# Placement of the next chunk's transpose and row-turn matmuls inside the tensor engine's step, with the row-store wait

A Trainium2 kernel in raw Bass, reviewed for correctness before it was run.

## The reference

~~~python
import numpy as np
import jax
import jax.numpy as jnp
def _softmax(x, axis=-1):
    return jax.nn.softmax(x, axis=axis)
def _gelu(x):
    return jax.nn.gelu(x, approximate=True)
def _silu(x):
    return jax.nn.silu(x)
def _sigmoid(x):
    return jax.nn.sigmoid(x)
def _layernorm(x, axis=-1, eps=1e-05):
    m = jnp.mean(x, axis=axis, keepdims=True)
    v = jnp.var(x, axis=axis, keepdims=True)
    return (x - m) / jnp.sqrt(v + eps)
def _scatter_add(tgt, idx, src, axis=0):
    return tgt.at[idx].add(src)
def _segment_sum(src, seg, n):
    return jax.ops.segment_sum(src, seg, n)
kernel_name = 'mk_dlrm_tower_d1_rec_r8_845043'
def setup_inputs(seed: int=0):
    np.random.seed(seed)
    _w = jnp.asarray
    def _rec_inputs():
        import jax
        import jax.numpy as jnp
        _tk = jax.random.key(seed)
        dense_ctx = jax.random.normal(jax.random.fold_in(_tk, 190), (512, 16), jnp.float32)
        ids = jnp.stack([jax.random.randint(jax.random.fold_in(_tk, 200 + f), (512,), 0, v, jnp.int32) for f, v in enumerate([1000, 1000, 1250, 1000, 1000, 125000, 125000, 1000, 1000, 125000, 12500, 125000, 1250, 1000, 12500, 1000, 1250, 125000, 12500, 125000, 1000, 1000, 1000, 1000, 1000, 1000, 1000, 125000, 1000, 12500, 1250, 1000, 125000, 1000, 1250, 125000, 12500, 1250, 1250])], axis=1)
        tbl_0 = 0.05 * jax.random.normal(jax.random.fold_in(_tk, 500 + 0), (1000, 16), jnp.float32)
        tbl_1 = 0.05 * jax.random.normal(jax.random.fold_in(_tk, 500 + 1), (1000, 16), jnp.float32)
        tbl_2 = 0.05 * jax.random.normal(jax.random.fold_in(_tk, 500 + 2), (1250, 16), jnp.float32)
        tbl_3 = 0.05 * jax.random.normal(jax.random.fold_in(_tk, 500 + 3), (1000, 16), jnp.float32)
        tbl_4 = 0.05 * jax.random.normal(jax.random.fold_in(_tk, 500 + 4), (1000, 16), jnp.float32)
        tbl_5 = 0.05 * jax.random.normal(jax.random.fold_in(_tk, 500 + 5), (125000, 16), jnp.float32)
        tbl_6 = 0.05 * jax.random.normal(jax.random.fold_in(_tk, 500 + 6), (125000, 16), jnp.float32)
        tbl_7 = 0.05 * jax.random.normal(jax.random.fold_in(_tk, 500 + 7), (1000, 16), jnp.float32)
        tbl_8 = 0.05 * jax.random.normal(jax.random.fold_in(_tk, 500 + 8), (1000, 16), jnp.float32)
        tbl_9 = 0.05 * jax.random.normal(jax.random.fold_in(_tk, 500 + 9), (125000, 16), jnp.float32)
        tbl_10 = 0.05 * jax.random.normal(jax.random.fold_in(_tk, 500 + 10), (12500, 16), jnp.float32)
        tbl_11 = 0.05 * jax.random.normal(jax.random.fold_in(_tk, 500 + 11), (125000, 16), jnp.float32)
        tbl_12 = 0.05 * jax.random.normal(jax.random.fold_in(_tk, 500 + 12), (1250, 16), jnp.float32)
        tbl_13 = 0.05 * jax.random.normal(jax.random.fold_in(_tk, 500 + 13), (1000, 16), jnp.float32)
        tbl_14 = 0.05 * jax.random.normal(jax.random.fold_in(_tk, 500 + 14), (12500, 16), jnp.float32)
        tbl_15 = 0.05 * jax.random.normal(jax.random.fold_in(_tk, 500 + 15), (1000, 16), jnp.float32)
        tbl_16 = 0.05 * jax.random.normal(jax.random.fold_in(_tk, 500 + 16), (1250, 16), jnp.float32)
        tbl_17 = 0.05 * jax.random.normal(jax.random.fold_in(_tk, 500 + 17), (125000, 16), jnp.float32)
        tbl_18 = 0.05 * jax.random.normal(jax.random.fold_in(_tk, 500 + 18), (12500, 16), jnp.float32)
        tbl_19 = 0.05 * jax.random.normal(jax.random.fold_in(_tk, 500 + 19), (125000, 16), jnp.float32)
        tbl_20 = 0.05 * jax.random.normal(jax.random.fold_in(_tk, 500 + 20), (1000, 16), jnp.float32)
        tbl_21 = 0.05 * jax.random.normal(jax.random.fold_in(_tk, 500 + 21), (1000, 16), jnp.float32)
        tbl_22 = 0.05 * jax.random.normal(jax.random.fold_in(_tk, 500 + 22), (1000, 16), jnp.float32)
        tbl_23 = 0.05 * jax.random.normal(jax.random.fold_in(_tk, 500 + 23), (1000, 16), jnp.float32)
        tbl_24 = 0.05 * jax.random.normal(jax.random.fold_in(_tk, 500 + 24), (1000, 16), jnp.float32)
        tbl_25 = 0.05 * jax.random.normal(jax.random.fold_in(_tk, 500 + 25), (1000, 16), jnp.float32)
        tbl_26 = 0.05 * jax.random.normal(jax.random.fold_in(_tk, 500 + 26), (1000, 16), jnp.float32)
        tbl_27 = 0.05 * jax.random.normal(jax.random.fold_in(_tk, 500 + 27), (125000, 16), jnp.float32)
        tbl_28 = 0.05 * jax.random.normal(jax.random.fold_in(_tk, 500 + 28), (1000, 16), jnp.float32)
        tbl_29 = 0.05 * jax.random.normal(jax.random.fold_in(_tk, 500 + 29), (12500, 16), jnp.float32)
        tbl_30 = 0.05 * jax.random.normal(jax.random.fold_in(_tk, 500 + 30), (1250, 16), jnp.float32)
        tbl_31 = 0.05 * jax.random.normal(jax.random.fold_in(_tk, 500 + 31), (1000, 16), jnp.float32)
        tbl_32 = 0.05 * jax.random.normal(jax.random.fold_in(_tk, 500 + 32), (125000, 16), jnp.float32)
        tbl_33 = 0.05 * jax.random.normal(jax.random.fold_in(_tk, 500 + 33), (1000, 16), jnp.float32)
        tbl_34 = 0.05 * jax.random.normal(jax.random.fold_in(_tk, 500 + 34), (1250, 16), jnp.float32)
        tbl_35 = 0.05 * jax.random.normal(jax.random.fold_in(_tk, 500 + 35), (125000, 16), jnp.float32)
        tbl_36 = 0.05 * jax.random.normal(jax.random.fold_in(_tk, 500 + 36), (12500, 16), jnp.float32)
        tbl_37 = 0.05 * jax.random.normal(jax.random.fold_in(_tk, 500 + 37), (1250, 16), jnp.float32)
        tbl_38 = 0.05 * jax.random.normal(jax.random.fold_in(_tk, 500 + 38), (1250, 16), jnp.float32)
        _rk = jax.random.fold_in(_tk, 7)
        W_top1 = 0.0693375 * jax.random.normal(jax.random.fold_in(_tk, 801), (208, 512), jnp.float32)
        W_top2 = 0.0441942 * jax.random.normal(jax.random.fold_in(_tk, 802), (512, 256), jnp.float32)
        W_top3 = 0.0625 * jax.random.normal(jax.random.fold_in(_tk, 803), (256, 1), jnp.float32)
        b_top1 = jnp.zeros((512,), jnp.float32)
        b_top2 = jnp.zeros((256,), jnp.float32)
        return (dense_ctx, ids, tbl_0, tbl_1, tbl_2, tbl_3, tbl_4, tbl_5, tbl_6, tbl_7, tbl_8, tbl_9, tbl_10, tbl_11, tbl_12, tbl_13, tbl_14, tbl_15, tbl_16, tbl_17, tbl_18, tbl_19, tbl_20, tbl_21, tbl_22, tbl_23, tbl_24, tbl_25, tbl_26, tbl_27, tbl_28, tbl_29, tbl_30, tbl_31, tbl_32, tbl_33, tbl_34, tbl_35, tbl_36, tbl_37, tbl_38, W_top1, b_top1, W_top2, b_top2, W_top3)
    dense_ctx, ids, tbl_0, tbl_1, tbl_2, tbl_3, tbl_4, tbl_5, tbl_6, tbl_7, tbl_8, tbl_9, tbl_10, tbl_11, tbl_12, tbl_13, tbl_14, tbl_15, tbl_16, tbl_17, tbl_18, tbl_19, tbl_20, tbl_21, tbl_22, tbl_23, tbl_24, tbl_25, tbl_26, tbl_27, tbl_28, tbl_29, tbl_30, tbl_31, tbl_32, tbl_33, tbl_34, tbl_35, tbl_36, tbl_37, tbl_38, W_top1, b_top1, W_top2, b_top2, W_top3 = _rec_inputs()
    def _L0_rec_setup():
        import jax, jax.numpy as jnp
        import numpy as np
        key = jax.random.key(seed)
        k1, k2, k3 = jax.random.split(key, 3)
        B, F0, D = (1024, 39, 16)
        L = 128
        hash_x = jax.random.normal(k1, (B, F0, D), dtype=jnp.float32)
        W0 = jax.random.normal(k2, (F0 * F0, L), dtype=jnp.float32) * 0.05
        W1 = jax.random.normal(k3, (F0 * (L // 2), L), dtype=jnp.float32) * 0.05
        return {'hash_x': hash_x, 'W0': W0, 'W1': W1}
    _L0_rec_all = _L0_rec_setup()
    _L0_rec_in = {k: v for k, v in _L0_rec_all.items() if k in ('W0', 'W1')}
    del _L0_rec_all
    return {'dense_ctx': dense_ctx, 'ids': ids, 'tbl_0': tbl_0, 'tbl_1': tbl_1, 'tbl_2': tbl_2, 'tbl_3': tbl_3, 'tbl_4': tbl_4, 'tbl_5': tbl_5, 'tbl_6': tbl_6, 'tbl_7': tbl_7, 'tbl_8': tbl_8, 'tbl_9': tbl_9, 'tbl_10': tbl_10, 'tbl_11': tbl_11, 'tbl_12': tbl_12, 'tbl_13': tbl_13, 'tbl_14': tbl_14, 'tbl_15': tbl_15, 'tbl_16': tbl_16, 'tbl_17': tbl_17, 'tbl_18': tbl_18, 'tbl_19': tbl_19, 'tbl_20': tbl_20, 'tbl_21': tbl_21, 'tbl_22': tbl_22, 'tbl_23': tbl_23, 'tbl_24': tbl_24, 'tbl_25': tbl_25, 'tbl_26': tbl_26, 'tbl_27': tbl_27, 'tbl_28': tbl_28, 'tbl_29': tbl_29, 'tbl_30': tbl_30, 'tbl_31': tbl_31, 'tbl_32': tbl_32, 'tbl_33': tbl_33, 'tbl_34': tbl_34, 'tbl_35': tbl_35, 'tbl_36': tbl_36, 'tbl_37': tbl_37, 'tbl_38': tbl_38, 'W_top1': W_top1, 'b_top1': b_top1, 'W_top2': W_top2, 'b_top2': b_top2, 'W_top3': W_top3, 'L0_rec_W0': _L0_rec_in['W0'], 'L0_rec_W1': _L0_rec_in['W1']}
def reference(dense_ctx, ids, tbl_0, tbl_1, tbl_2, tbl_3, tbl_4, tbl_5, tbl_6, tbl_7, tbl_8, tbl_9, tbl_10, tbl_11, tbl_12, tbl_13, tbl_14, tbl_15, tbl_16, tbl_17, tbl_18, tbl_19, tbl_20, tbl_21, tbl_22, tbl_23, tbl_24, tbl_25, tbl_26, tbl_27, tbl_28, tbl_29, tbl_30, tbl_31, tbl_32, tbl_33, tbl_34, tbl_35, tbl_36, tbl_37, tbl_38, W_top1, b_top1, W_top2, b_top2, W_top3, L0_rec_W0, L0_rec_W1):
    import jax
    import jax.numpy as jnp
    def _L0_rec_ref(hash_x, W0, W1):
        import jax, jax.numpy as jnp
        import numpy as np
        x0 = hash_x
        B, F0, D = x0.shape
        L = W0.shape[1]
        z0 = jnp.einsum('bid,bjd->bdij', x0, x0).reshape(B, D, F0 * F0)
        cur0 = jax.nn.relu(jnp.einsum('bdk,kl->bld', z0, W0))
        next_h, direct0 = jnp.split(cur0, 2, axis=1)
        Fk = next_h.shape[1]
        z1 = jnp.einsum('bid,bjd->bdij', x0, next_h).reshape(B, D, F0 * Fk)
        cur1 = jax.nn.relu(jnp.einsum('bdk,kl->bld', z1, W1))
        result = jnp.concatenate([direct0, cur1], axis=1)
        return jnp.sum(result, axis=-1)
    e = jnp.stack([tbl_0[ids[:, 0]], tbl_1[ids[:, 1]], tbl_2[ids[:, 2]], tbl_3[ids[:, 3]], tbl_4[ids[:, 4]], tbl_5[ids[:, 5]], tbl_6[ids[:, 6]], tbl_7[ids[:, 7]], tbl_8[ids[:, 8]], tbl_9[ids[:, 9]], tbl_10[ids[:, 10]], tbl_11[ids[:, 11]], tbl_12[ids[:, 12]], tbl_13[ids[:, 13]], tbl_14[ids[:, 14]], tbl_15[ids[:, 15]], tbl_16[ids[:, 16]], tbl_17[ids[:, 17]], tbl_18[ids[:, 18]], tbl_19[ids[:, 19]], tbl_20[ids[:, 20]], tbl_21[ids[:, 21]], tbl_22[ids[:, 22]], tbl_23[ids[:, 23]], tbl_24[ids[:, 24]], tbl_25[ids[:, 25]], tbl_26[ids[:, 26]], tbl_27[ids[:, 27]], tbl_28[ids[:, 28]], tbl_29[ids[:, 29]], tbl_30[ids[:, 30]], tbl_31[ids[:, 31]], tbl_32[ids[:, 32]], tbl_33[ids[:, 33]], tbl_34[ids[:, 34]], tbl_35[ids[:, 35]], tbl_36[ids[:, 36]], tbl_37[ids[:, 37]], tbl_38[ids[:, 38]]], axis=1)
    z = _L0_rec_ref(e, L0_rec_W0, L0_rec_W1)
    z = z.reshape(z.shape[0], -1)
    h = jnp.concatenate([z, dense_ctx], axis=1)
    h = jnp.maximum(h @ W_top1 + b_top1, 0.0)
    h = jnp.maximum(h @ W_top2 + b_top2, 0.0)
    y = h @ W_top3
    return y
_drawn_inputs = setup_inputs
def setup_inputs(seed=0):
    import zlib
    import numpy as np
    out = dict(_drawn_inputs(seed))
    spreads = {'b_top1': (0.0, 0.8), 'b_top2': (0.0, 0.453)}
    factors = {'tbl_0': 8.0,
     'tbl_1': 8.0,
     'tbl_2': 8.0,
     'tbl_3': 8.0,
     'tbl_4': 8.0,
     'tbl_5': 8.0,
     'tbl_6': 8.0,
     'tbl_7': 8.0,
     'tbl_8': 8.0,
     'tbl_9': 8.0,
     'tbl_10': 8.0,
     'tbl_11': 8.0,
     'tbl_12': 8.0,
     'tbl_13': 8.0,
     'tbl_14': 8.0,
     'tbl_15': 8.0,
     'tbl_16': 8.0,
     'tbl_17': 8.0,
     'tbl_18': 8.0,
     'tbl_19': 8.0,
     'tbl_20': 8.0,
     'tbl_21': 8.0,
     'tbl_22': 8.0,
     'tbl_23': 8.0,
     'tbl_24': 8.0,
     'tbl_25': 8.0,
     'tbl_26': 8.0,
     'tbl_27': 8.0,
     'tbl_28': 8.0,
     'tbl_29': 8.0,
     'tbl_30': 8.0,
     'tbl_31': 8.0,
     'tbl_32': 8.0,
     'tbl_33': 8.0,
     'tbl_34': 8.0,
     'tbl_35': 8.0,
     'tbl_36': 8.0,
     'tbl_37': 8.0,
     'tbl_38': 8.0,
     'L0_rec_W1': 8.0}
    for name, (base, spread) in spreads.items():
        noise = np.random.default_rng([zlib.crc32(name.encode()), seed]).standard_normal(out[name].shape)
        drawn = base * np.exp(spread * noise) if base else spread * noise
        out[name] = jnp.asarray(drawn.astype(out[name].dtype))
    for name, factor in factors.items():
        out[name] = (out[name] * factor).astype(out[name].dtype)
    return out
~~~

## The kernel before

This version passed the check below.

~~~python
from contextlib import ExitStack
import numpy as np
import concourse.bass as bass
from concourse import mybir
ALU = mybir.AluOpType
ACT = mybir.ActivationFunctionType
F32 = mybir.dt.float32
BF16 = mybir.dt.bfloat16
I32 = mybir.dt.int32
AX_X = mybir.AxisListType.X
P = 128
R = 64
F = 39
D = 16
B = 512
NF1 = 64
L = 128
PARTS = 3
U = -(-F // 2)
XP = 2 * PARTS * U
XR = 3 * F
BT = B // R
DC = 8
NC = DC * R
Q = D // DC
CH = BT * Q
SHIFTS = F // 2 + 1
T0 = -(-SHIFTS // 3)
T1 = -(-F // 2)
K0 = [F * sum(g + T0 * r < SHIFTS for r in range(3)) for g in range(T0)]
K1 = [NF1 * min(2, F - 2 * t) for t in range(T1)]
RING = 4
ROWS = XR + T0 - 1
STORES = -(-ROWS // F)
UNROLL = 4
SLOTS = UNROLL
GROUP = 4
PER = T0 + T1
GROUPS = T1 // GROUP
H1, H2 = 512, 256
M1, M2 = H1 // P, H2 // P
DENSE = 16
T_AT = 1
TURN_AT = T0
CUR1_SUM_AT, DIRECT_SUM_AT = 3, T0 + 3
H1_AT, H2_AT, Y_AT, H1_DIRECT_AT = 12, 16, 21, 24
LOOPS = (CH - 2) // UNROLL
PART_COLS = [(0, B - R), (B - R, B)]
FIRST_PAIRS = 16
assert T1 % GROUP == 0 and SHIFTS > 2 * T0
def turned(p):
    return (p % F - T0 * (p // F)) % F
def spread_matrix():
    cols = [[turned(p) for p in range(XR)]]
    cols += [[(p + g) % F for p in range(K0[g])] for g in range(T0)]
    m = np.zeros((2, PARTS, U, 1 + T0, 2, 2, P), np.float32)
    for c, picks in enumerate(cols):
        for p, f in enumerate(picks):
            for d in range(2):
                m[d, :, f // 2, c, d, f % 2, p] = 1.0
    return m.reshape(XP, 1 + T0, 4, P)
def tower(nc, ids, table_starts, dense_t, table, spread_c, ident_c, w0a, w0b, w1, wt1, b1, wt2, b2, wt3, out):
    with ExitStack() as ctx:
        def sb(name, shape, dt=F32):
            return ctx.enter_context(nc.sbuf_tensor(name, shape, dt))
        def bank(name):
            return ctx.enter_context(nc.psum_tensor(name, [P, NC], F32))
        def sem(name):
            return ctx.enter_context(nc.semaphore(name))
        ids_sb = sb("ids_sb", [P, BT * U], I32)
        starts_sb = sb("starts_sb", [P, BT * U], I32)
        rows_sb = sb("rows_sb", [P, BT * U], I32)
        spread = sb("spread", [XP, 1 + T0, 4, P], BF16)
        ident = sb("ident", [P, P], BF16)
        w0_ij = sb("w0_ij", [XR, T0, L])
        w0_ji = sb("w0_ji", [XR, T0, L])
        w0_sum = sb("w0_sum", [XR, T0, L])
        w1_sb = sb("w1_sb", [P, T1, L])
        wt1_a = sb("wt1_a", [P, H1])
        wt1_b = sb("wt1_b", [P, H1])
        wt2_sb = sb("wt2_sb", [P, M1, H2])
        wt3_sb = sb("wt3_sb", [P, M2])
        b1_sb = sb("b1_sb", [P, M1])
        b2_sb = sb("b2_sb", [P, M2])
        e = sb("e", [P, BT, U * D])
        rest = sb("rest", [P, D, U])
        x_rows = nc.dram_tensor("x_rows", [SLOTS, ROWS, NC], F32, kind="Internal").ap()
        parts = sb("parts", [P, BT * D, PARTS, U], BF16)
        xp = sb("xp", [XP, 2, NC], BF16)
        x_turned = sb("x_turned", [XR, 2, NC])
        opnd0 = sb("opnd0", [XR, T0, NC])
        opnd1 = sb("opnd1", [P, T1 + GROUP, NC])
        hh = sb("hh", [P, 2, NC])
        prod = sb("prod", [P, RING, NC])
        direct = sb("direct", [P, NC])
        cur1 = sb("cur1", [P, NC])
        direct_q = sb("direct_q", [P, CH, R])
        cur1_q = sb("cur1_q", [P, CH, R])
        zin_a = sb("zin_a", [P, B])
        zin_b = sb("zin_b", [P, B])
        h1_sb = sb("h1_sb", [P, M1, B])
        h2_sb = sb("h2_sb", [P, M2, B])
        y_sb = sb("y_sb", [1, B])
        ring = [bank(f"ring{r}") for r in range(RING)]
        acc0 = bank("acc0")
        acc1 = bank("acc1")
        xt_ps = bank("xt_ps")
        turned_ps = bank("turned_ps")
        h2_ps = [xt_ps, turned_ps]
        ids_in = sem("ids_in")
        spread_in = sem("spread_in")
        ident_in = sem("ident_in")
        w0_in = sem("w0_in")
        w1_in = sem("w1_in")
        mlp_in = sem("mlp_in")
        gathered = [sem(f"gathered{t}") for t in range(BT)]
        gathered_first = sem("gathered_first")
        rows_ready = sem("rows_ready")
        split_step = sem("split_step")
        split_first = sem("split_first")
        split_done = sem("split_done")
        x_stored = sem("x_stored")
        opnd0_in = sem("opnd0_in")
        opnd1_in = [sem(f"opnd1_in{g}") for g in range(GROUPS + 1)]
        zeroed = sem("zeroed")
        w0_ready = sem("w0_ready")
        transposed = sem("transposed")
        xp_ready = sem("xp_ready")
        turned_mm = sem("turned_mm")
        turned_ready = sem("turned_ready")
        spread_done = sem("spread_done")
        prod_ready = sem("prod_ready")
        contracted = sem("contracted")
        h_ready = sem("h_ready")
        cur1_ready = sem("cur1_ready")
        direct_summed = sem("direct_summed")
        cur1_summed = sem("cur1_summed")
        zin_a_ready = sem("zin_a_ready")
        zin_b_ready = sem("zin_b_ready")
        h1_mm = sem("h1_mm")
        h1_ready = sem("h1_ready")
        h2_mm = sem("h2_mm")
        h2_ready = sem("h2_ready")
        y_mm = sem("y_mm")
        y_ready = sem("y_ready")
        stored = sem("stored")
        block = ctx.enter_context(nc.Block())
        FIRST, LAST = (0, -1), (0, CH - 1)
        def chunk(c, more=0):
            return c[0] * UNROLL + (c[1] + more)
        def at(c, where):
            return isinstance(c[0], int) and c == where
        def made(c, k):
            if at(c, FIRST):
                return k
            return c[0] * (UNROLL * PER) + (T0 + c[1] * PER + k - (T0 if at(c, LAST) else 0))
        def place1(parity, t):
            return T1 + t if t < GROUP and parity % 2 else t
        def products(c):
            return range(T0) if at(c, FIRST) else range(T0, PER) if at(c, LAST) else range(PER)
        def split(ops, engine, t, u0, u1, done, before):
            x = e[:, t, u0 * D:u1 * D].rearrange("p (u d) -> p d u", d=D)
            high, middle, low = (parts[:, t * D:(t + 1) * D, k, u0:u1] for k in range(PARTS))
            left = rest[:, :, u0:u1]
            ops.tensor_copy(high, x).then_inc(done, 1)
            engine.wait_ge(done, before + 1)
            ops.tensor_tensor(left, x, high, ALU.subtract).then_inc(done, 1)
            engine.wait_ge(done, before + 2)
            ops.tensor_copy(middle, left).then_inc(done, 1)
            engine.wait_ge(done, before + 3)
            return ops.tensor_tensor(low, left, middle, ALU.subtract)
        def run_steps(engine, step):
            step((0, 0), (0, 1))
            with engine.Fori(0, LOOPS) as i:
                for r in range(1, 1 + UNROLL):
                    step((i, r), (i, r + 1))
            for c in range(1 + LOOPS * UNROLL, CH):
                step((0, c), (0, c + 1) if c + 1 < CH else None)
        def known_after(c, n):
            return not isinstance(c[0], int) or c[1] + n < CH
        @block.sync
        def _(sp):
            sp.dma_start(ids_sb[:, :], ids).then_inc(ids_in, 16)
            sp.dma_start(starts_sb[:, :], table_starts).then_inc(ids_in, 16)
            sp.dma_start(ident[:, :], ident_c).then_inc(ident_in, 16)
            sp.dma_start(spread[:, :, :, :], spread_c).then_inc(spread_in, 16)
            def store(c, more):
                sp.wait_ge(turned_ready, chunk(c, more + 1))
                rows = x_rows[(c[1] + more) % SLOTS]
                for r in range(0, ROWS, F):
                    n = min(F, ROWS - r)
                    sp.dma_start(rows[r:r + n, :], x_turned[0:n, (c[1] + more) % 2, :]
                                 ).then_inc(x_stored, 16)
            def load0(c, more):
                sp.wait_ge(x_stored, STORES * 16 * chunk(c, more + 1))
                rows = x_rows[(c[1] + more) % SLOTS]
                shifted = bass.AP(rows.tensor, rows.offset, [[NC, XR], [NC, T0], [1, NC]])
                sp.dma_start(opnd0[:, :, :], shifted).then_inc(opnd0_in, 16)
            def load1(c, g):
                rows = x_rows[(c[1] + 1) % SLOTS][0:F + 1, :].rearrange("(t h) n -> h t n", h=2)
                for half in range(2):
                    last = min((g + 1) * GROUP, (F - half + 1) // 2) - 1
                    first, end = place1(c[1] + 1, g * GROUP), place1(c[1] + 1, last) + 1
                    sp.dma_start(opnd1[half * NF1:(half + 1) * NF1, first:end, :],
                                 rows[half, g * GROUP:last + 1, :].partition_broadcast(NF1)
                                 ).then_inc(opnd1_in[first // GROUP], 16)
            def step(c, following):
                if known_after(c, 1):
                    load1(c, 0)
                if known_after(c, 2):
                    store(c, 2)
                    load0(c, 2)
                if known_after(c, 1):
                    for g in range(1, GROUPS):
                        sp.wait_ge(prod_ready, made(c, T0 + GROUP * (g + 1)))
                        load1(c, g)
            store(FIRST, 1)
            store(FIRST, 2)
            load0(FIRST, 2)
            for g in range(GROUPS):
                load1(FIRST, g)
            run_steps(sp, step)
            sp.wait_ge(y_ready, len(PART_COLS))
            sp.dma_start(out, y_sb[:, :]).then_inc(stored, 16)
            sp.wait_ge(stored, 16)
        MLP_IN = 8 * 16
        @block.gpsimd
        def _(pool):
            def gather(t):
                for u in range(U):
                    n = R if 2 * u + 1 == F else P
                    at_u = t * U + u
                    pool.indirect_dma_start(
                        out=e[0:n, t, u * D:(u + 1) * D], out_offset=None, in_=table,
                        in_offset=bass.IndirectOffsetOnAxis(ap=rows_sb[0:n, at_u:at_u + 1], axis=0),
                    ).then_inc(gathered_first if t == 0 and u < FIRST_PAIRS else gathered[t], 16)
            pool.wait_ge(ids_in, 32)
            nc.gpsimd.tensor_tensor(rows_sb[:, :], ids_sb[:, :], starts_sb[:, :],
                                    ALU.add).then_inc(rows_ready, 1)
            pool.wait_ge(rows_ready, 1)
            gather(0)
            for t in range(1, BT):
                gather(t)
                pool.wait_ge(gathered[t], 16 * U)
                pool.wait_ge(split_done, t)
                split(nc.gpsimd, pool, t, 0, U, split_step, 3 * (t - 1)).then_inc(split_done, 1)
        @block.tensor
        def _(pe):
            def transpose(c, more):
                n = chunk(c, more)
                pe.wait_ge(split_done, c[0] * (UNROLL // Q) + ((c[1] + more) // Q + 1))
                if not at(c, FIRST) or more != 1:
                    pe.wait_ge(xp_ready, n)
                for j in range(DC // 2):
                    lhs = parts[:, bass.ds(n * DC + 2 * j, 2), :, :].rearrange("p d k u -> p (d k u)")
                    last = nc.tensor.matmul(xt_ps[0:XP, j * P:(j + 1) * P], lhs, ident[:, :],
                                            start=True, stop=True)
                last.then_inc(transposed, 1)
            def pick(to, m, which, slot):
                for d in range(2):
                    for parity in range(2):
                        cols = xp[:, slot, :].rearrange("k (j o b) -> k j o b", o=2, b=R)
                        last = nc.tensor.matmul(
                            to[0:m, :].rearrange("m (j o b) -> m j o b", o=2, b=R)[:, :, d, :],
                            spread[:, which, 2 * d + parity, 0:m], cols[:, :, parity, :],
                            start=(parity == 0), stop=(parity == 1))
                return last
            def turn(c, more):
                pe.wait_ge(xp_ready, chunk(c, more + 1))
                if not at(c, FIRST) or more != 1:
                    pe.wait_ge(turned_ready, chunk(c, more))
                pick(turned_ps, XR, 0, (c[1] + more) % 2).then_inc(turned_mm, 1)
            def spread_first(k):
                pick(ring[k % RING], K0[k], k + 1, 0).then_inc(spread_done, 1)
            def contract(c, k):
                if k == 0 and not at(c, FIRST):
                    pe.wait_ge(h_ready, chunk(c, 1))
                if k == T0 and not at(c, (0, 0)):
                    pe.wait_ge(cur1_ready, chunk(c))
                pe.wait_ge(prod_ready, made(c, k + 1))
                z = prod[:, (k + 1) % RING, :]
                if k < T0:
                    ins = nc.tensor.matmul(acc0[:, :], w0_sum[0:K0[k], k, :], z[0:K0[k], :],
                                           start=(k == 0), stop=(k == T0 - 1))
                else:
                    t = k - T0
                    ins = nc.tensor.matmul(acc1[:, :], w1_sb[0:K1[t], t, :], z[0:K1[t], :],
                                           start=(t == 0), stop=(t == T1 - 1))
                ins.then_inc(contracted, 1)
            def mlp_h1(part, half):
                lo, hi = PART_COLS[part]
                pe.wait_ge(zin_b_ready if half else zin_a_ready, part + 1)
                for m in range(M1):
                    cols = slice(m * P, (m + 1) * P)
                    w, z = ((wt1_a, zin_a), (wt1_b, zin_b))[half]
                    ins = nc.tensor.matmul(ring[m][:, lo:hi], w[:, cols], z[:, lo:hi],
                                           start=(half == 0), stop=(half == 1))
                    if half:
                        ins.then_inc(h1_mm, 1)
            def mlp_h2(part):
                lo, hi = PART_COLS[part]
                for k in range(M1):
                    pe.wait_ge(h1_ready, part * M1 + k + 1)
                    for m in range(M2):
                        ins = nc.tensor.matmul(h2_ps[m][:, lo:hi], wt2_sb[:, k, m * P:(m + 1) * P],
                                               h1_sb[:, k, lo:hi], start=(k == 0), stop=(k == M1 - 1))
                        if k == M1 - 1:
                            ins.then_inc(h2_mm, 1)
            def mlp_y(part):
                lo, hi = PART_COLS[part]
                for m in range(M2):
                    pe.wait_ge(h2_ready, part * M2 + m + 1)
                    ins = nc.tensor.matmul(acc0[0:1, lo:hi], wt3_sb[:, m:m + 1], h2_sb[:, m, lo:hi],
                                           start=(m == 0), stop=(m == M2 - 1))
                ins.then_inc(y_mm, 1)
            def step(c, following):
                for k in products(c):
                    contract(c, k)
                    if known_after(c, 2):
                        if k == T_AT:
                            transpose(c, 2)
                        if k == TURN_AT:
                            turn(c, 2)
                    if at(c, LAST):
                        if k == H1_AT:
                            pe.wait_ge(mlp_in, MLP_IN)
                            pe.wait_ge(h_ready, CH)
                            mlp_h1(0, 0)
                            mlp_h1(0, 1)
                        if k == H2_AT:
                            mlp_h2(0)
                        if k == Y_AT:
                            mlp_y(0)
                        if k == H1_DIRECT_AT:
                            pe.wait_ge(h1_ready, M1)
                            mlp_h1(1, 0)
            pe.wait_ge(ident_in, 16)
            transpose(FIRST, 1)
            pe.wait_ge(spread_in, 16)
            turn(FIRST, 1)
            for k in range(RING):
                spread_first(k)
            transpose(FIRST, 2)
            turn(FIRST, 2)
            pe.wait_ge(w0_ready, 1)
            for k in products(FIRST):
                contract(FIRST, k)
                if k + RING < T0:
                    spread_first(k + RING)
            pe.wait_ge(w1_in, 32)
            run_steps(pe, step)
            mlp_h1(1, 1)
            mlp_h2(1)
            mlp_y(1)
        @block.scalar
        def _(act):
            act.dma_start(w0_ij[:, :, :], w0a).then_inc(w0_in, 16)
            act.dma_start(w0_ji[:, :, :], w0b).then_inc(w0_in, 16)
            whole = F * NF1 // P
            act.dma_start(w1_sb[:, 0:whole, :],
                         w1[0:whole * P, :].rearrange("(t p) l -> p t l", p=P)).then_inc(w1_in, 16)
            act.dma_start(w1_sb[0:K1[-1], whole, :], w1[whole * P:, :]).then_inc(w1_in, 16)
            act.wait_ge(zeroed, 2)
            act.dma_start(wt1_a[0:DENSE, :], wt1[NF1 + L:, :]).then_inc(mlp_in, 16)
            act.dma_start(wt1_a[NF1:P, :], wt1[0:NF1, :]).then_inc(mlp_in, 16)
            act.dma_start(wt1_b[:, :], wt1[NF1:NF1 + L, :]).then_inc(mlp_in, 16)
            act.dma_start(zin_a[0:DENSE, :], dense_t).then_inc(mlp_in, 16)
            act.dma_start(wt2_sb[:, :, :], wt2.rearrange("(m p) n -> p m n", p=P)).then_inc(mlp_in, 16)
            act.dma_start(wt3_sb[:, :], wt3).then_inc(mlp_in, 16)
            act.dma_start(b1_sb[:, :], b1).then_inc(mlp_in, 16)
            act.dma_start(b2_sb[:, :], b2).then_inc(mlp_in, 16)
            def take_xp(c, more):
                act.wait_ge(transposed, chunk(c, more + 1))
                nc.scalar.activation(xp[:, (c[1] + more) % 2, :], xt_ps[0:XP, :],
                                     ACT.Copy).then_inc(xp_ready, 1)
            def take_turned(c, more):
                act.wait_ge(turned_mm, chunk(c, more + 1))
                nc.scalar.activation(x_turned[:, (c[1] + more) % 2, :], turned_ps[0:XR, :],
                                     ACT.Copy).then_inc(turned_ready, 1)
            def take_h(c):
                act.wait_ge(contracted, made(c, T0))
                h = hh[:, (c[1] + 1) % 2, :]
                nc.scalar.activation(h[0:NF1, :], acc0[0:NF1, :], ACT.Relu)
                nc.scalar.activation(h[NF1:P, :], acc0[0:NF1, :], ACT.Relu)
                nc.scalar.activation(direct[NF1:P, :], acc0[NF1:P, :], ACT.Relu).then_inc(h_ready, 1)
            def mlp(part):
                lo, hi = PART_COLS[part]
                act.wait_ge(mlp_in, MLP_IN)
                for m in range(M1):
                    act.wait_ge(h1_mm, part * M1 + m + 1)
                    nc.scalar.activation(h1_sb[:, m, lo:hi], ring[m][:, lo:hi], ACT.Relu,
                                         bias=b1_sb[:, m:m + 1]).then_inc(h1_ready, 1)
                for m in range(M2):
                    act.wait_ge(h2_mm, part * M2 + m + 1)
                    nc.scalar.activation(h2_sb[:, m, lo:hi], h2_ps[m][:, lo:hi], ACT.Relu,
                                         bias=b2_sb[:, m:m + 1]).then_inc(h2_ready, 1)
                act.wait_ge(y_mm, part + 1)
                nc.scalar.activation(y_sb[:, lo:hi], acc0[0:1, lo:hi], ACT.Copy).then_inc(y_ready, 1)
            def step(c, following):
                if at(c, LAST):
                    mlp(0)
                if known_after(c, 2):
                    take_xp(c, 2)
                if known_after(c, 1):
                    take_h(c)
                if known_after(c, 2):
                    take_turned(c, 2)
                act.wait_ge(contracted, made(c, PER))
                nc.scalar.activation(cur1[:, :], acc1[:, :], ACT.Relu).then_inc(cur1_ready, 1)
            take_xp(FIRST, 1)
            take_turned(FIRST, 1)
            take_xp(FIRST, 2)
            take_turned(FIRST, 2)
            take_h(FIRST)
            run_steps(act, step)
            mlp(1)
        @block.vector
        def _(dve):
            def product(c, k):
                if k == 0:
                    dve.wait_ge(turned_ready, chunk(c, 2))
                    if not at(c, FIRST):
                        dve.wait_ge(opnd0_in, 16 * chunk(c, 1))
                if at(c, FIRST):
                    dve.wait_ge(spread_done, k + 1)
                if k == T0:
                    dve.wait_ge(h_ready, chunk(c, 1))
                    dve.wait_ge(opnd1_in[place1(c[1], 0) // GROUP],
                                32 * (c[0] * (UNROLL // 2) + (c[1] // 2 + 1)))
                elif k > T0 and (k - T0) % GROUP == 0:
                    dve.wait_ge(opnd1_in[(k - T0) // GROUP], 32 * chunk(c, 1))
                since = RING - 1 if k + 1 < RING else RING
                if not (at(c, FIRST) and k < since):
                    dve.wait_ge(contracted, made(c, k + 1 - since))
                m = (K0 + K1)[k]
                if k >= T0:
                    x, other = opnd1[:, place1(c[1], k - T0), :], hh[:, c[1] % 2, :]
                else:
                    x = ring[k % RING] if at(c, FIRST) else opnd0[:, k, :]
                    other = x_turned[:, (c[1] + 1) % 2, :]
                nc.vector.tensor_tensor(prod[0:m, (k + 1) % RING, :], x[0:m, :], other[0:m, :],
                                        ALU.mult).then_inc(prod_ready, 1)
            def sum_direct(c):
                dve.wait_ge(h_ready, chunk(c, 2))
                n = chunk(c, 1)
                nc.vector.tensor_reduce(direct_q[NF1:P, bass.ds(n, 1), :].rearrange("p a b -> p (a b)"),
                                        direct[NF1:P, :].rearrange("p (d b) -> p b d", d=DC),
                                        AX_X, ALU.add).then_inc(direct_summed, 1)
            def sum_cur1(c, more):
                dve.wait_ge(cur1_ready, chunk(c, more + 1))
                n = chunk(c, more)
                nc.vector.tensor_reduce(cur1_q[:, bass.ds(n, 1), :].rearrange("p a b -> p (a b)"),
                                        cur1[:, :].rearrange("p (d b) -> p b d", d=DC),
                                        AX_X, ALU.add).then_inc(cur1_summed, 1)
            def zin(to, sums, p0, t0, t1, summed):
                dve.wait_ge(summed, Q * t1)
                dve.wait_ge(mlp_in, MLP_IN)
                return nc.vector.tensor_reduce(
                    to[p0:P, t0 * R:t1 * R].rearrange("p (t b) -> p t b", b=R),
                    sums[p0:P, t0 * Q:t1 * Q, :].rearrange("p (t q) b -> p t b q", q=Q),
                    AX_X, ALU.add)
            def step(c, following):
                for k in products(c):
                    product(c, k)
                    if at(c, FIRST):
                        continue
                    if k == (CUR1_SUM_AT if not at(c, LAST) else T0) and not at(c, (0, 0)):
                        sum_cur1(c, -1)
                    if k == DIRECT_SUM_AT and not at(c, LAST):
                        sum_direct(c)
                    if at(c, (0, CH - 2)) and k == T0 + 8:
                        zin(zin_a, direct_q, NF1, 0, BT - 1, direct_summed).then_inc(zin_a_ready, 1)
                    if at(c, (0, CH - 2)) and k == PER - 1:
                        zin(zin_b, cur1_q, 0, 0, BT - 1, cur1_summed).then_inc(zin_b_ready, 1)
                    if at(c, LAST) and k == T0 + 2:
                        zin(zin_a, direct_q, NF1, BT - 1, BT, direct_summed).then_inc(zin_a_ready, 1)
            nc.vector.memset(wt1_a[:, :], 0.0).then_inc(zeroed, 1)
            nc.vector.memset(zin_a[:, :], 0.0).then_inc(zeroed, 1)
            nc.vector.memset(e[R:P, :, (U - 1) * D:], 0.0).then_inc(zeroed, 1)
            dve.wait_ge(w0_in, 32)
            nc.vector.tensor_tensor(w0_sum[:, :, :], w0_ij[:, :, :], w0_ji[:, :, :],
                                    ALU.add).then_inc(w0_ready, 1)
            dve.wait_ge(gathered_first, 16 * FIRST_PAIRS)
            split(nc.vector, dve, 0, 0, FIRST_PAIRS, split_first, 0)
            dve.wait_ge(gathered[0], 16 * (U - FIRST_PAIRS))
            split(nc.vector, dve, 0, FIRST_PAIRS, U, split_first, 3).then_inc(split_done, 1)
            step(FIRST, None)
            sum_direct(FIRST)
            run_steps(dve, step)
            sum_cur1(LAST, 0)
            zin(zin_b, cur1_q, 0, BT - 1, BT, cur1_summed).then_inc(zin_b_ready, 1)
def layer0_rows():
    ij = np.full((XR, T0), -1)
    ji = np.full((XR, T0), -1)
    for g in range(T0):
        for p in range(K0[g]):
            i, j = turned(p), (p + g) % F
            ij[p, g] = i * F + j
            ji[p, g] = j * F + i if i != j else -1
    return ij, ji
def by_gather(x):
    x = np.concatenate([x, np.zeros((B, 2 * U - F), x.dtype)], axis=1)
    return np.ascontiguousarray(x.reshape(BT, R, U, 2).transpose(3, 1, 0, 2)).reshape(P, BT * U)
def kernel(**inputs):
    import ml_dtypes
    import concourse.bacc as bacc
    from concourse.bass_utils import run_bass_kernel_spmd
    a = {k: np.ascontiguousarray(v) for k, v in inputs.items()}
    w0 = np.concatenate([a["L0_rec_W0"], np.zeros((1, L), np.float32)])
    ij, ji = layer0_rows()
    tables = [a[f"tbl_{f}"] for f in range(F)]
    starts = np.cumsum([0] + [len(t) for t in tables[:-1]]).astype(np.int32)
    arrays = {
        "ids": by_gather(a["ids"]),
        "table_starts": by_gather(np.broadcast_to(starts, (B, F))),
        "dense_t": np.ascontiguousarray(a["dense_ctx"].T),
        "table": np.concatenate(tables),
        "spread_c": spread_matrix().astype(ml_dtypes.bfloat16),
        "ident_c": np.eye(P, dtype=ml_dtypes.bfloat16),
        "w0a": w0[ij],
        "w0b": w0[ji],
        "w1": a["L0_rec_W1"],
        "wt1": a["W_top1"],
        "b1": np.ascontiguousarray(a["b_top1"].reshape(M1, P).T),
        "wt2": a["W_top2"],
        "b2": np.ascontiguousarray(a["b_top2"].reshape(M2, P).T),
        "wt3": np.ascontiguousarray(a["W_top3"].reshape(M2, P).T),
    }
    nc = bacc.Bacc("TRN2", target_bir_lowering=False, num_devices=1)
    t = {k: nc.dram_tensor(k, v.shape, mybir.dt.from_np(v.dtype), kind="ExternalInput").ap()
         for k, v in arrays.items()}
    out = nc.dram_tensor("y", (1, B), F32, kind="ExternalOutput").ap()
    tower(nc, t["ids"], t["table_starts"], t["dense_t"], t["table"], t["spread_c"], t["ident_c"],
          t["w0a"], t["w0b"], t["w1"], t["wt1"], t["b1"], t["wt2"], t["b2"], t["wt3"], out)
    r = run_bass_kernel_spmd(nc, [arrays], core_ids=[0])
    return r.results[0]["y"].reshape(B, 1)
~~~

## The change

Each pipeline step contracts layer 0 of chunk c+1 and layer 1 of chunk c, while the tensor engine also prepares chunk c+2 by a transpose and a row turn. The change moves that preparation from after product 1 (layer 0) and product 7 (the first of layer 1) to after products 10 and 12, both in layer 1. Layer 0's contractions then run without interruption, and the gather and split of a new batch tile have longer to finish. The store-count wait is rewritten with its factors in a different order.

~~~diff
--- before.py
+++ after.py
@@ -39,10 +39,10 @@
 GROUPS = T1 // GROUP
 H1, H2 = 512, 256
 M1, M2 = H1 // P, H2 // P
 DENSE = 16
-T_AT = 1
-TURN_AT = T0
+T_AT = 10
+TURN_AT = 12
 CUR1_SUM_AT, DIRECT_SUM_AT = 3, T0 + 3
 H1_AT, H2_AT, Y_AT, H1_DIRECT_AT = 12, 16, 21, 24
 LOOPS = (CH - 2) // UNROLL
 PART_COLS = [(0, B - R), (B - R, B)]
@@ -191,9 +191,9 @@
                     n = min(F, ROWS - r)
                     sp.dma_start(rows[r:r + n, :], x_turned[0:n, (c[1] + more) % 2, :]
                                  ).then_inc(x_stored, 16)
             def load0(c, more):
-                sp.wait_ge(x_stored, STORES * 16 * chunk(c, more + 1))
+                sp.wait_ge(x_stored, 16 * STORES * chunk(c, more + 1))
                 rows = x_rows[(c[1] + more) % SLOTS]
                 shifted = bass.AP(rows.tensor, rows.offset, [[NC, XR], [NC, T0], [1, NC]])
                 sp.dma_start(opnd0[:, :, :], shifted).then_inc(opnd0_in, 16)
             def load1(c, g):
~~~

## The check

The check is the build for the chip, then a run in the instruction-level simulator with its race detector on. The run must end, and the outputs must be finite and agree with the reference within bounds. The ways it can end:

A. it passes
B. a data race: two accesses to the same memory (SBUF, PSUM or DRAM) that nothing orders, a PSUM bank conflict among them
C. a semaphore race: a wait that different increments can meet, or an increment or clear that is not ordered with a wait and can change what the wait sees
D. deadlock or hang: instructions wait on each other for ever, whether the build finds the cycle, the simulator stops, or the run times out
E. NaN or inf turns up in an output or on the way
F. wrong values: finite, but they differ from the reference by more than the check allows
G. a read of memory that was never written or still holds another tile's data, or an access out of bounds
H. the build refuses the kernel: no space, an operand or instruction that the hardware rules do not allow, or a check of the builder such as low-precision accumulation
I. the chip stops the program with an error

## The review, before the run

The constants are T0=7, T1=20, PER=27, CH=16, RING=4, STORES=4, GROUPS=5 and LOOPS=3. Steps run 0, then 1..12 in the loop, then 13..15. The preamble calls `transpose(FIRST, …)` and `turn(FIRST, …)` directly, so the new positions affect only steps 0..13.

**Deadlock through ScalarE's order (least trusted place).** ScalarE runs `take_xp(c, 2)`, then `take_h(c)`, `take_turned(c, 2)` and cur1. The h of step c therefore cannot appear until PE has transposed, now after `contract(c, 10)`.

- VectorE waits for that h in `sum_direct(c)`, `dve.wait_ge(h_ready, chunk(c, 2))`, at k = DIRECT_SUM_AT = 10.
- The vector step calls `product(c, k)` before it tests for `sum_direct`, so product 10 is issued before the wait.
- Product 10 needs `contracted` at made(c, 7). Contract 10 needs `prod_ready` at made(c, 11), which product 10 supplies.
- `transpose(c, 2)` then needs `xp_ready` ≥ c+2, supplied by step c-1, and `split_done`, supplied by GpSimd after VectorE's first increment. It increments `transposed`; ScalarE copies xp and makes h; VectorE resumes.
- There is no slack: T_AT = 11 would need product 11, which sits behind `sum_direct`, and would close a cycle. At 10 it is open.

**Turn at 12.** Products 11 and 12 follow `sum_direct(c)`, which needs only `take_xp` and `take_h`. `turn(c, 2)` needs `xp_ready` ≥ c+3, already on its way, and `turned_ready` ≥ c+2 from the previous step. `take_turned` comes after `take_h` on ScalarE, so no cycle forms.

**Other h waits.** `product(c, T0)` waits for `h_ready` ≥ c+1 and contract 0 waits for the same value. Both are met by `take_h(c-1)`. Contract 7 waits for `cur1_ready` ≥ c, met by step c-1.

**Sync queue.** `store(c, 2)` now waits for work behind product 12 of step c. Products 7..12 use opnd1 loads issued in step c-1, and product 0 uses `load0(c-1, 2)`. Nothing before product 12 needs a load that SP issues in step c. The later `load1(c, g)` waits are on products that no longer depend on SP in that step.

**opnd0 reuse.** `load0(c, 2)` overwrites what products 0..6 of step c read. The order is product, `contracted`, turn, `turned_mm`, `turned_ready`, SP. TURN_AT must be at least 6, and 12 is.

**x_turned.** `take_turned(c, 2)` overwrites chunk c's slot. Its readers were step c-1's products and a store whose `x_stored` wait precedes the `opnd0_in` that product (c-1, 0), or for c = 0 product (0, 0), waits on. Safe.

**xp and xt_ps.** xp's slot was last read by turn(c-2, 2), and ScalarE waited on its `turned_mm`. The transpose waits for the previous `take_xp` before rewriting xt_ps. Safe.

**x_rows.** Four slots. The slot for chunk c+2 last held chunk c-2, whose opnd1 loads VectorE waited for in step c-2. Safe.

**opnd1.** Group 0 alternates places. The other groups wait for `made(c, T0 + GROUP * (g + 1))`. Unchanged.

**direct, cur1, hh.** `take_h(c+1)` still follows products of step c+1, issued after `sum_direct(c)`. hh alternates by parity. The cur1 rewrite follows contract 26, well after `sum_cur1` at k=3.

**PSUM.** The preparation matmuls now fall inside acc1's open accumulation group but write the separate tensors xt_ps and turned_ps, a full bank each. By the Trainium skill's PSUM page, a start flag clears written-bits only in its own bank. The old turn, after contract 7, also fell inside that group.

**Counts.** There are still 16 transposes, 16 turns and 16 copies of each. The last preparation is at step 13, since `known_after(c, 2)` is false at 14. The final-layer reuse of xt_ps and turned_ps is behind `h1_ready`, which ScalarE raises after all `take_*` calls.

**The other edit.** `16 * STORES * chunk(...)` equals `STORES * 16 * chunk(...)`: 64 per chunk.

**Numerics and shapes.** No operand, dtype or accumulation order changes.

Chances: A 94, B 1.5, C 0.5, D 3, E 0.2, F 0.4, G 0.2, H 0.1, I 0.1.

Forecast: A.

## The result

The version passed the check.

## An earlier try

An earlier version of this change deadlocked:

~~~text
DeadlockException: Deadlock detected!
simulate(): machine quiescent with 24 timeline(s) still parked — deadlock:
  core 0 I-1862: parked on SemWait { wait: SyncWait { sync_type: semaphore, id: 129, ant_name: Some("transposed"), wait_mode: sem_ge_imm, wait_value: Some(3), wait_reg: None }, receive_overhead_ns: 8 }
  core 0 I-1864: parked on DeviceAcquire { device: Engine { engine: Activation, component: WAIT_STAGE }, role: OTHER, parts: DeviceParts { mask: 65535, mode: 0 } }
  core 0 I-1865: parked on DeviceAcquire { device: Engine { engine: Activation, component: WAIT_STAGE }, role: OTHER, parts: DeviceParts { mask: 65535, mode: 0 } }
  core 0 I-1866: parked on DeviceAcquire { device: Engine { engine: Activation, component: WAIT_STAGE }, role: OTHER, parts: DeviceParts { mask: 65535, mode: 0 } }
  core 0 I-1868: parked on DeviceAcquire { device: Engine { engine: Activation, component: WAIT_STAGE }, role: OTHER, parts: DeviceParts { mask: 65535, mode: 0 } }
  core 0 I-1870: parked on DeviceAcquire { device: Engine { engine: Activation, component: WAIT_STAGE }, role: OTHER, parts: DeviceParts { mask: 65535, mode: 0 } }
[cut]
~~~

From that version to this one:

~~~diff
--- before.py
+++ after.py
@@ -40,8 +40,8 @@
 H1, H2 = 512, 256
 M1, M2 = H1 // P, H2 // P
 DENSE = 16
-T_AT = 13
-TURN_AT = 15
+T_AT = 10
+TURN_AT = 12
 CUR1_SUM_AT, DIRECT_SUM_AT = 3, T0 + 3
 H1_AT, H2_AT, Y_AT, H1_DIRECT_AT = 12, 16, 21, 24
 LOOPS = (CH - 2) // UNROLL
~~~

## Which parts matter

Each of these was run through the same check:

- the change without its part at lines 43 to 44 (from `T_AT = 1`) of the kernel before: passed the check
- the change without its part at lines 195 to 195 (from `sp.wait_ge(x_stored, STORES * 16 * chunk(c, more + 1))`) of the kernel before: passed the check

## Why

The risk is a cycle among VectorE, ScalarE and PE. Their code orders within one step are as follows.

- **VectorE** issues `product(c, k)` and only then tests `if k == DIRECT_SUM_AT`. With `DIRECT_SUM_AT = T0 + 3 = 10`, `sum_direct(c)` stands after product 10 and before product 11.
- **ScalarE** runs `take_xp(c, 2)` first and `take_h(c)` second.
- **PE** runs `contract(c, k)` and then, at `if k == T_AT:`, `transpose(c, 2)`.

The waits between them form a chain. `sum_direct(c)` waits at `dve.wait_ge(h_ready, chunk(c, 2))`, and `take_h(c)` raises that semaphore. `take_h(c)` stands behind `take_xp`, which waits for `transposed`, and PE raises `transposed` after contract `T_AT`. Contract `T_AT` waits at `pe.wait_ge(prod_ready, made(c, k + 1))`, so it needs product `T_AT`.

At `T_AT = 10`, product 10 stands before `sum_direct` on VectorE, so the chain ends there. In step 0, `made(c, 11)` is 18: seven products from the first pass plus products 0 to 10.

The earlier try decides the failing side. It had `T_AT = 13` and stopped with ScalarE parked on `transposed` with `wait_value: Some(3)`. That is `take_xp((0, 0), 2)`, since `chunk` gives 0 + (0 + 3), and the two first-pass transposes had supplied only 2.

The code explains the stop. The third transpose stood after contract 13. PE could not pass contract 11, which needs `prod_ready` at 19. Product 11 stood behind `sum_direct`, which waited for `h_ready` at 2, and that increment stood behind ScalarE's parked wait. The printed log is cut before any VectorE or PE line, so those two corners come from the code.

`T_AT = 11` would close the same cycle by this reading (not run).

**The turn.** `turn(c, 2)` needs `xp_ready` at c+3, so it must follow the transpose; 12 follows 10. `take_turned` stands after `take_h` on ScalarE, so a step's `h_ready` does not wait for the same step's turn. `TURN_AT` below `T_AT` would leave PE waiting on a copy of a transpose still behind it (not run).

**opnd0.** `load0(c, 2)` overwrites what products 0 to 6 of step c read. It follows a store that waits for `turned_ready`, hence for the turn after contract 12, hence for those products. A turn placed before contract 6 would lose this route, but by the code the order would still hold: `take_turned(c, 2)` stands behind `take_h(c)`, which waits for `contracted` at `made(c, T0)`, past contract 6 (not run).

**The sync queue.** SP now waits later in `store(c, 2)`. Products 7 to 26 of step c read opnd1 loads issued in step c-1 or before, so none waits for SP's work of step c.

**xp.** Chunk 2 goes into slot 0, which `spread_first` also reads in the first pass. PE's program order puts those reads before the step-0 transpose, and ScalarE's copy waits for that transpose.

**The other edit.** `16 * STORES * chunk(...)` and `STORES * 16 * chunk(...)` are both 64 per chunk. The change without this part passed, and so did the change without the two constants.

The runs do not settle whether `TURN_AT = 15` would pass with `T_AT = 10`, because the try changed both constants together. They also do not show whether the move saves time.

## On a chip

No chip run is shown. By the code, the freedom from deadlock rests on each engine's program order and on semaphore counts rather than on timing, so it should carry over; whether the later transpose and turn make the kernel faster is left open.

## The review in hindsight

The deciding step was the first item: "The vector step calls `product(c, k)` before it tests for `sum_direct`, so product 10 is issued before the wait." Together with the order of `take_xp` and `take_h` on ScalarE, it gives the exact limit. The review then named the nearest failing value, "T_AT = 11 would need product 11, which sits behind `sum_direct`, and would close a cycle." The earlier try at 13 failed at ScalarE's wait on `transposed`, where that cycle predicts it.

These two lines were off. "TURN_AT must be at least 6" is stricter than the code: `take_turned(c, 2)` stands behind `take_h(c)`, which already waits for contract 6 of the same step, so opnd0's reuse is ordered wherever the turn stands. "xp's slot was last read by turn(c-2, 2)" does not hold for step 0: slot 0 is last read there by `spread_first`, through `pick(ring[k % RING], K0[k], k + 1, 0)`. The conclusion stands, since those matmuls precede the step-0 transpose in PE's order and `take_xp` waits for that transpose.

## What to carry to other kernels

When an instruction is moved later within one engine's stream, list what other in-order engines have queued behind its result, and follow each wait back to the moved place. A legal position can end at one exact index: here 10 passes, 13 deadlocked, and the code puts the limit at the reduction that VectorE issues after product 10. Check whether that other engine issues its blocking wait before or after the instruction of the same index, since that order decides the limit.
